# A change to a kernel

A Trainium2 kernel in raw Bass. Each change is traced through the code before it is run; then its result is given, and at the end why.

## The inputs

From the reference program:

~~~python
kernel_name = 'mk_audio_tower_d4_tok_audfeat512_r4_ff4e6c'
~~~

The reference program's inputs, by name, type and shape:

~~~text
x: float32 [16, 375, 128]
L0_tok_W: float32 [128, 640]
L0_tok_b: float32 [128]
L0_attn_w_qkv: float32 [1536, 128]
L0_attn_u_qkv: float32 [128]
L0_attn_sigma_qkv: float32 []
L0_attn_w_out: float32 [128, 512]
L0_attn_b_out: float32 [128]
L0_attn_u_out: float32 [512]
L0_attn_sigma_out: float32 []
L0_attn_temperature: float32 []
L0_ffn_weight: float32 [128, 128]
L1_attn_Wq: float32 [128, 128]
L1_attn_bq: float32 [128]
L1_attn_Wk: float32 [128, 128]
L1_attn_bk: float32 [128]
L1_attn_Wv: float32 [128, 128]
L1_attn_bv: float32 [128]
L1_attn_Wo: float32 [128, 128]
L1_attn_bo: float32 [128]
L1_attn_gamma: float32 [128]
L1_attn_beta: float32 [128]
L1_ffn_Wg: float32 [128, 8]
L1_ffn_W: float32 [8, 128, 512]
L1_ffn_V: float32 [8, 128, 512]
L1_ffn_W2: float32 [8, 512, 128]
L2_attn_w_q_u: float32 [128, 512]
L2_attn_w_k_u: float32 [128, 512]
L2_attn_w_v_u: float32 [128, 512]
L2_attn_w_q_c: float32 [128, 512]
L2_attn_w_k_c: float32 [128, 512]
L2_attn_w_v_c: float32 [128, 512]
L2_attn_w_out: float32 [512, 128]
L2_ffn_gamma: float32 [128]
L2_ffn_beta: float32 [128]
L2_ffn_Wd: float32 [64, 128, 128]
L2_ffn_spline_bases: float32 [64, 128, 16]
L2_ffn_spline_slopes: float32 [64, 128, 16]
L2_ffn_Wu: float32 [64, 128, 128]
L2_ffn_scale: float32 [64]
L3_attn_Wq: float32 [128, 128]
L3_attn_Wk: float32 [128, 128]
L3_attn_Wv: float32 [128, 128]
L3_attn_gn_weight: float32 [128]
L3_attn_gn_bias: float32 [128]
L3_ffn_router_w: float32 [128, 8]
L3_ffn_router_b: float32 [8]
L3_ffn_gate_up_proj: float32 [8, 128, 512]
L3_ffn_gate_up_proj_bias: float32 [8, 512]
L3_ffn_down_proj: float32 [8, 256, 128]
L3_ffn_down_proj_bias: float32 [8, 128]
~~~

## The kernel

This version passes the check below. Parts that the changes do not touch are left out, as marked.

~~~python
from contextlib import ExitStack
import numpy as np
import concourse.bass as bass
from concourse import mybir
F32 = mybir.dt.float32
BF16 = mybir.dt.bfloat16
I32 = mybir.dt.int32
U32 = mybir.dt.uint32
U8 = mybir.dt.uint8
ALU = mybir.AluOpType
ACT = mybir.ActivationFunctionType
AX = mybir.AxisListType
P = 128
NB = 16
TIN = 375
# ... lines 16 to 23 left out
EPS = 1e-5
# ... lines 25 to 28 left out
    def sb(name, shape, dt=F32):
        return ctx.enter_context(nc.sbuf_tensor(f"{prefix}_{name}", shape, dt))
# ... lines 31 to 49 left out
def tdnn_stage(nc, chip, dram):
    with ExitStack() as ctx:
        sb, sem = open_stage(nc, ctx, "tdnn")
        xT = sb("xT", [P, NB * TIN])
        wT = sb("wT", [P, TAPS, P])
        bias = sb("bias", [P, 1])
# ... lines 56 to 61 left out
        ROWS = NB // 4
        @block.sync
        def _(sp):
            sp.dma_start(wT[:, :, :], dram["tok_wT"]).then_inc(w_in, 16)
            sp.dma_start(bias[:, :], dram["tok_b"]).then_inc(w_in, 16)
            for q in range(4):
                part = slice(q * ROWS * TIN, (q + 1) * ROWS * TIN)
                sp.dma_start(xT[:, part], dram["xT"][:, part]).then_inc(x_in[q], 16)
# ... lines 70 to 89 left out
        def _(act):
            act.wait_ge(w_in, 32)
            act.preload_act_table(ACT.Exp)
            act.sem_inc(bank_free, 2)
            with act.Fori(0, NB // 2) as i:
                for j in range(2):
                    act.wait_ge(conv_done, 2 * i + j + 1)
                    nc.scalar.activation(chip.hT[:, 2 * i + j, 0:T], chip.bank[j][:, 0:T], ACT.Relu,
                                         bias=bias[:, 0:1]).then_inc(bank_free, 1)
# ... lines 99 to 103 left out
def norm_stage(nc, chip, name, src, dst, gamma=None, beta=None, add_to=None, centre=None, average=None, on_sync=None, between=None):
    with ExitStack() as ctx:
        sb, sem = open_stage(nc, ctx, name)
        W = 2 * CH
        N = NTOK // W
# ... lines 109 to 148 left out
        def _(act):
# ... lines 150 to 158 left out
            for n in range(N):
# ... lines 160 to 164 left out
                nc.scalar.activation(rstd[:, n % 2, :].rearrange("p (k c) -> p k c", k=2), var, ACT.Ln,
                                     bias=chip.eps[:, 0:1]).then_inc(logged, 1)
                act.wait_ge(logged, n + 1)
                nc.scalar.activation(rstd[:, n % 2, :], rstd[:, n % 2, :], ACT.Exp, scale=-0.5).then_inc(rooted, 1)
            act.preload_act_table(ACT.Exp)
        @block.vector
        def _(dve):
            for n in range(N):
# ... lines 173 to 176 left out
                part = dst[:, cols].rearrange("p (k c) -> p k c", k=2)
                root = rstd[:, n % 2, :].rearrange("p (k c) -> p k c", k=2)
                if add_to is None:
                    nc.vector.tensor_tensor(part, cen[n % 3], root, ALU.mult).then_inc(scaled, 1)
                else:
                    nc.vector.scalar_tensor_tensor(out=part, in0=cen[n % 3], scalar=gamma, in1=root, op0=ALU.mult,
# ... lines 183 to 187 left out
DH = 64
# ... lines 189 to 192 left out
def spectral_stage(nc, chip, dram):
    with ExitStack() as ctx:
        sb, sem = open_stage(nc, ctx, "sn")
# ... lines 196 to 207 left out
        part = sb("part", [P, 2])
# ... lines 209 to 242 left out
        def _(dve):
# ... lines 244 to 270 left out
            nc.vector.tensor_tensor(part[:, :], ratio[:, :], inv[:, :], ALU.mult).then_inc(dve_step, 1)
            dve.wait_ge(dve_step, 13)
            nc.vector.tensor_tensor(inv[:, :], part[:, :], root[:, :], ALU.add).then_inc(dve_step, 1)
# ... lines 274 to 277 left out
            nc.vector.tensor_tensor(part[:, 0:1], root[:, 0:1], temp[:, :], ALU.mult).then_inc(dve_step, 1)
            dve.wait_ge(dve_step, 16)
            nc.vector.tensor_scalar(chip.a0_wT[:, 0:INNER], chip.a0_wT[:, 0:INNER], part[:, 0:1], None,
# ... lines 281 to 291 left out
def attention0_stage(nc, chip, dram):
    with ExitStack() as ctx:
        sb, sem = open_stage(nc, ctx, "at0")
        RING = 6
# ... lines 296 to 320 left out
        S, TB = chip.pairs[0:2], chip.pairs[2]
# ... lines 322 to 326 left out
        def there(i, kind, off):
            return kind == "mid" or 0 <= i + off < NB
        def offset(name):
            return 1 if name in NEXT else -1 if name == "y" else 0
        def in_row(i):
            return [m for m in NAMES if there(i, "edge", offset(m))]
# ... lines 333 to 357 left out
        def _(pool):
# ... lines 359 to 361 left out
            def row(i, kind, par):
                for d in range(HALVES):
                    for k in range(2):
                        s = (2 * d + k - 2) % PSTEPS
                        back = 0 if d >= 1 else -1
                        if there(i, kind, back):
                            n = PSTEPS * (i + back) + s
                            pool.wait_ge(inv_done, n + 1)
                            for e in range(2):
                                prow = probs[:, s % RING, e, 0:T]
                                ins = nc.gpsimd.tensor_scalar(prow, prow, inverse[:, s % RING, e:e + 1], 1.0, ALU.mult,
                                                              ALU.mult)
                            ins.then_inc(probs_done, 1)
# ... lines 375 to 379 left out
        def _(pe):
            pe.wait_ge(pads, 1)
            def misc(i, kind, par, name):
                if not there(i, kind, offset(name)):
# ... lines 384 to 403 left out
            def scores(i, kind, s):
# ... lines 405 to 409 left out
                for e in range(2):
                    at = slice(DH * e, DH * e + DH)
                    mm = nc.tensor.matmul(S[s % 2][:, e, 0:T], qT[at, hp, t * P:(t + 1) * P], kT[at, hp, 0:T])
# ... lines 413 to 415 left out
            def turn(i, kind, d, k):
                s, back = late(d, k)
                if not there(i, kind, back):
# ... lines 419 to 423 left out
                for e in range(2):
                    for j in range(QT):
                        mm = nc.tensor.transpose(TB[:, e, j * P:(j + 1) * P], probs[:, s % RING, e, j * P:(j + 1) * P],
                                                 chip.ident[:, :])
                mm.then_inc(turned, 1)
            def weigh(i, kind, hp, back):
                if not there(i, kind, back):
# ... lines 431 to 445 left out
            def row(i, kind, par):
                for d in range(HALVES):
                    if there(i, kind, 0):
# ... lines 449 to 460 left out
        def _(act):
            def keep(i, kind, name):
                if name == "y" or not there(i, kind, offset(name)):
# ... lines 464 to 472 left out
            def exponent(i, s):
                for e in range(2):
# ... lines 475 to 477 left out
                    nc.scalar.activation(prow, prow, ACT.Exp, scale=-1.0, bias=negmax[:, s % RING, e:e + 1],
                                         accum_out=rowsum[:, s % RING, e:e + 1]).then_inc(exp_done, 1)
            def row(i, kind, par):
                for d in range(HALVES):
                    if there(i, kind, 0):
                        exponent(i, 2 * d)
                    keep(i, kind, MISC[d][0])
                    if there(i, kind, 0):
                        exponent(i, 2 * d + 1)
                    if d in PV_AT and there(i, kind, 0 if d >= 4 else -1):
# ... lines 488 to 495 left out
        def _(dve):
            def mask(i, s):
# ... lines 498 to 501 left out
                dve.sem_inc(scores_seen, 1)
# ... lines 503 to 506 left out
            def invert(i, kind, d, k):
                s = (2 * d + k - 2) % PSTEPS
                back = 0 if d >= 1 else -1
                if not there(i, kind, back):
# ... lines 511 to 514 left out
            def keep_turned(i, kind, d, k):
                s, back = late(d, k)
                if not there(i, kind, back):
# ... lines 518 to 523 left out
                nc.vector.tensor_copy(probsT[:, hp % 2, :, :, t * P:(t + 1) * P],
                                      TB[:, :, 0:TP].rearrange("p e (j q) -> p e j q", j=QT)).then_inc(turned_out, 1)
            def row(i, kind, par):
                for d in range(HALVES):
                    if there(i, kind, 0):
# ... lines 529 to 531 left out
                    if there(i, kind, 0):
                        mask(i, 2 * d + 1)
                    invert(i, kind, d, 1)
                    if d == 3 and there(i, kind, -1):
# ... lines 536 to 542 left out
def fp8_stage(nc, chip, dram, xn):
    with ExitStack() as ctx:
        sb, sem = open_stage(nc, ctx, "fp8")
# ... lines 546 to 552 left out
        scale = sb("scale", [P, 2])
# ... lines 554 to 584 left out
        def _(dve):
# ... lines 586 to 597 left out
            nc.vector.tensor_scalar(scale[:, :], inv[:, :], FP8_MAX, None, ALU.mult).then_inc(step, 1)
            dve.wait_ge(step, 3)
            nc.vector.reciprocal(unscale[:, :], scale[:, :]).then_inc(step, 1)
# ... lines 601 to 615 left out
            quantise(wq[:, :], chip.f0_w[:, :], scale[:, 1:2], t[:, 0, 0:P], m[:, 0, 0:P], w_ready, 0).then_inc(w_ready, 1)
# ... lines 617 to 624 left out
            for g in range(PIECES):
                cols = slice(g * W, (g + 1) * W)
                quantise(q[:, cols], xn[:, cols], scale[:, 0:1], t[:, g % 2, :], m[:, g % 2, :], step,
# ... lines 628 to 639 left out
def attention1_stage(nc, chip, dram, xn):
    with ExitStack() as ctx:
        sb, sem = open_stage(nc, ctx, "at1")
# ... lines 643 to 683 left out
        def there(i, kind, off):
            return kind == "mid" or 0 <= i + off < NB
        def in_row(i, kind):
            return [m for m in MISC if there(i, kind, OFFSET[m])]
# ... lines 688 to 709 left out
        def _(pool):
# ... lines 711 to 719 left out
            def row(i, kind, par):
# ... lines 721 to 723 left out
                if there(i, kind, 1):
# ... lines 725 to 737 left out
        def _(sp):
            def row(i, kind, par):
                if there(i, kind, -2):
# ... lines 741 to 748 left out
                if there(i, kind, 1):
# ... lines 750 to 765 left out
                if there(i, kind, -1):
# ... lines 767 to 778 left out
        def _(pe):
            pe.wait_ge(pads, 6)
            def turn(source, at):
                return nc.tensor.transpose(M[:, at * P:(at + 1) * P], source, chip.ident[:, :])
            def field(par, t, b, which):
                return qk[:, par, t, b, which, :, :].rearrange("p g c -> p (g c)")
            def misc(i, kind, par, name):
                if not there(i, kind, OFFSET[name]):
# ... lines 787 to 815 left out
            def direct(i, kind, par, s):
# ... lines 817 to 824 left out
                for e, g in enumerate(groups):
                    at = slice(32 * g, 32 * g + 32)
                    mm = nc.tensor.matmul(PAIR[2 * s % 3][:, e, 0:T], qT[at, par, b, t * P:(t + 1) * P],
                                          kT[at, par, b, 0:T])
                mm.then_inc(direct_done, 1)
            def turned(i, kind, par, s):
# ... lines 831 to 842 left out
                for e, g in enumerate(groups):
                    at = slice(32 * g, 32 * g + 32)
                    mm = nc.tensor.matmul(PAIR[(2 * s + 1) % 3][0:n, e, 0:T],
                                          kT[at, par if back == 0 else 1 - par, b, t * P:t * P + n], qmax[at, b, 0:T])
# ... lines 847 to 858 left out
            def row(i, kind, par):
                for s in range(STEPS):
                    if there(i, kind, 0):
# ... lines 862 to 864 left out
                    if s == 4 and there(i, kind, -1):
                        weigh(i, kind, par, 0)
                    if s == 10 and there(i, kind, -1):
                        weigh(i, kind, par, 1)
                    if there(i, kind, lagged(s)[2]):
# ... lines 870 to 874 left out
        def _(act):
            act.wait_ge(pads, 6)
            def keep(i, kind, par, name):
                if name not in ("q0", "q1", "k0", "k1", "max0", "max1", "ctx") or not there(i, kind, OFFSET[name]):
# ... lines 879 to 905 left out
            def row(i, kind, par):
                for s in range(STEPS):
                    for name in at_step(s)[:1]:
                        keep(i, kind, par, name)
                    if s == 4 and there(i, kind, -1):
                        keep_out(i, kind, 0)
                    if s == 10 and there(i, kind, -1):
                        keep_out(i, kind, 1)
                    if there(i, kind, lagged(s)[2]):
# ... lines 915 to 919 left out
        def _(dve):
            dve.wait_ge(pads, 6)
            def keep(i, kind, par, name):
                if name[:3] not in ("pro", "out", "y") or not there(i, kind, OFFSET[name]):
# ... lines 924 to 953 left out
            def row(i, kind, par):
                for s in range(STEPS):
                    if there(i, kind, 0):
# ... lines 957 to 962 left out
        sb, sem = open_stage(nc, ctx, name)
# ... lines 964 to 971 left out
QGELU = 1.702
PARTS = 3
# ... lines 974 to 979 left out
def dispatch_stage(nc, chip, name, xn, w_router, b_router, moe):
    with ExitStack() as ctx:
        sb, sem = open_stage(nc, ctx, name)
# ... lines 983 to 1001 left out
        before = sb("before", [P, PARTS])
# ... lines 1003 to 1066 left out
        def _(dve):
            at = [0]
            def then(ins):
                at[0] += 1
                ins.then_inc(step, 1)
                dve.wait_ge(step, at[0])
# ... lines 1073 to 1087 left out
            assert at[0] == ONE_DONE
# ... lines 1089 to 1092 left out
            assert at[0] == SCAN_DONE
# ... lines 1094 to 1116 left out
            assert at[0] == DIAG_DONE
            then(nc.vector.tensor_tensor(moe.weight[1][:, :], moe.weight[1][:, :], moe.weight[0][:, :], ALU.mult))
            first = at[0]
# ... lines 1120 to 1131 left out
def routed_stage(nc, chip, name, moe, F, biased):
    with ExitStack() as ctx:
        sb, sem = open_stage(nc, ctx, name)
        R = 4
# ... lines 1136 to 1165 left out
        y_done = sem("y_done")
        y_kept = sem("y_kept")
# ... lines 1168 to 1174 left out
        TB, TH, Y, CB = chip.bank[4], chip.bank[5], chip.bank[6], chip.bank[7]
# ... lines 1176 to 1207 left out
        def _(sp):
# ... lines 1209 to 1217 left out
            for n in range(MOE_BLOCKS + OUT_LAG):
                if n + R - 1 < MOE_BLOCKS:
                    load(n + R - 1)
                if n >= OUT_LAG:
                    m = n - OUT_LAG
                    sp.wait_ge(y_kept, m + 1)
                    sp.dma_start(chip.part_y[part_of(m)][rows_of(m), :], y[:, m % R, :]).then_inc(stored[m % R], 16)
        @block.tensor
        def _(pe):
            def turn(n):
# ... lines 1228 to 1230 left out
                nc.tensor.transpose(TB[:, 0:P], xs[:, n % R, :], chip.ident[:, :]).then_inc(turned, 1)
            def finish(n, expert):
                pe.wait_ge(hT_ready, n + 1)
                if n >= 1:
                    pe.wait_ge(y_kept, n)
                for f in range(F):
                    down = (chip.f3_wd if biased else chip.f1_w2)[:, bass.ds(expert, 1), f, :]
                    mm = nc.tensor.matmul(Y[:, 0:P], hT[:, n % 2, f * P:(f + 1) * P], down, start=(f == 0),
                                          stop=(f == F - 1))
                mm.then_inc(y_done, 1)
# ... lines 1241 to 1281 left out
        def _(act):
            act.preload_act_table(ACT.Silu)
            def keep_x(n):
# ... lines 1285 to 1287 left out
                nc.scalar.activation(xT[:, n % 2, :], TB[:, 0:P], ACT.Copy).then_inc(xT_ready, 1)
            def keep_hidden(n):
                act.wait_ge(hid_turned, n + 1)
                if n >= 2:
                    act.wait_ge(y_done, n - 1)
                nc.scalar.activation(hT[:, n % 2, :], TH[:, 0:W], ACT.Copy).then_inc(hT_ready, 1)
            def bend(n):
                if n >= 2:
                    act.wait_ge(hid_done, n - 1)
                if biased:
                    act.wait_ge(lin_done, n + 1)
                    nc.scalar.activation(silu[:, n % 2, :], lin[:, n % 2, 0:W], ACT.Silu,
                                         scale=QGELU).then_inc(silu_done, 1)
# ... lines 1301 to 1315 left out
        def _(dve):
            def keep_y(n, expert):
                dve.wait_ge(y_done, n + 1)
                if n >= R:
                    dve.wait_ge(stored[n % R], 16 * (n // R))
                if biased:
                    nc.vector.tensor_tensor(y[:, n % R, :], Y[:, 0:P], chip.f3_bdown[:, bass.ds(expert, 1), :].rearrange("p a c -> p (a c)"),
                                            ALU.add).then_inc(y_kept, 1)
                else:
                    nc.vector.tensor_copy(y[:, n % R, :], Y[:, 0:P]).then_inc(y_kept, 1)
# ... lines 1326 to 1405 left out
    chip.a2_w = {n: later("a2_" + n, [P, INNER]) for n in ("qu", "ku", "vu", "qc", "kc", "vc")}
    chip.a2_wo = later("a2_wo", [P, PAIRS, P])
    chip.look_mask = later("look_mask", [P, 2, P])
    chip.past_mask = later("past_mask", [P, 2, P])
    chip.future = later("future", [P, 2, P])
def attention2_stage(nc, chip, dram):
    with ExitStack() as ctx:
        sb, sem = open_stage(nc, ctx, "at2")
        NPAIR = NB * PAIRS
        STEPS = NPAIR * QT
        RING = 6
# ... lines 1417 to 1476 left out
        def part(p, t, N):
# ... lines 1478 to 1486 left out
        def _(pe):
# ... lines 1488 to 1514 left out
            for s in range(FIRST, LAST):
# ... lines 1516 to 1566 left out
                if turn_of(s):
# ... lines 1568 to 1573 left out
                    for e in range(2):
                        for j in range(u + 1):
                            mm = nc.tensor.transpose(ST[:, e, base + j * P:base + (j + 1) * P],
                                                     part(q, u, TP)[:, e, j * P:(j + 1) * P], chip.ident[:, :])
# ... lines 1578 to 1582 left out
        def _(act):
# ... lines 1584 to 1588 left out
            for s in range(FIRST, LAST):
                p, t = divmod(s, QT)
                if 0 <= s < STEPS:
# ... lines 1592 to 1594 left out
                    nc.scalar.activation(both[:, p % 2, t, :, near(t):CH], RAW[:, :, near(t):CH], ACT.Tanh,
                                         scale=0.5 * SCALE2).then_inc(look_bent, 1)
# ... lines 1597 to 1600 left out
                if 0 <= r < STEPS:
                    q, u = divmod(r, QT)
                    for e in range(2):
                        act.wait_ge(max_done, 2 * r + e + 1)
                        prow = part(q, u, (u + 1) * P)[:, e, :]
                        nc.scalar.activation(prow, prow, ACT.Exp, scale=-1.0, bias=negmax[:, r % RING, e:e + 1],
                                             accum_out=rowsum[:, r % RING, e:e + 1]).then_inc(exp_done, 1)
                r = s - 1
                if 0 <= r < STEPS:
# ... lines 1610 to 1613 left out
                    nc.scalar.activation(bent[:, r % 2, :, 0:(u + 1) * P], SU[:, :, 0:(u + 1) * P], ACT.Tanh,
                                         scale=-1.0).then_inc(tanh_done, 1)
# ... lines 1616 to 1619 left out
        def _(dve):
# ... lines 1621 to 1634 left out
            for s in range(FIRST, LAST):
# ... lines 1636 to 1643 left out
                if 0 <= r < STEPS:
                    q, u = divmod(r, QT)
                    N = (u + 1) * P
# ... lines 1647 to 1650 left out
                    dve.sem_inc(sc_seen, 1)
                    for e in range(2):
                        nc.vector.tensor_tensor_reduce(part(q, u, N)[:, e, :], ST[:, e, 0:N], bent[:, r % 2, e, 0:N],
# ... lines 1654 to 1671 left out
                if 0 <= r < STEPS:
                    u = r % QT
                    N = (u + 1) * P
# ... lines 1675 to 1684 left out
        def _(pool):
            for s in range(0, LAST):
# ... lines 1687 to 1692 left out
                if 0 <= r < STEPS:
                    q, u = divmod(r, QT)
                    pool.wait_ge(inv_done, r + 1)
                    for e in range(2):
                        prow = part(q, u, (u + 1) * P)[:, e, :]
                        ins = nc.gpsimd.tensor_scalar(prow, prow, inverse[:, r % RING, e:e + 1], 1.0, ALU.mult, ALU.mult)
                    ins.then_inc(probs_done, 1)
# ... lines 1700 to 1715 left out
def key_xpos_stage(nc, chip, kx):
    with ExitStack() as ctx:
        sb, sem = open_stage(nc, ctx, "kx")
        part = sb("part", [P, 2, TP])
# ... lines 1720 to 1735 left out
        def _(dve):
            dve.sem_inc(swapped, 2)
            with dve.Fori(0, NB // 2) as i:
                for j in range(2):
                    row = kx[:, bass.ds(2 * i + j, 1), :]
                    dve.wait_ge(done, 2 * i + j + 1)
                    nc.vector.tensor_tensor(part[:, j, :], A[j][:, 0:TP], chip.xcos[:, :], ALU.mult)
                    nc.vector.tensor_tensor(row, B[j][:, 0:TP], chip.xsin[:, :], ALU.mult).then_inc(swapped, 1)
                    dve.wait_ge(swapped, 2 * i + j + 3)
                    nc.vector.tensor_tensor(row, row, part[:, j, :], ALU.add).then_inc(added, 1)
def retention_stage(nc, chip, kx):
    with ExitStack() as ctx:
        sb, sem = open_stage(nc, ctx, "ret")
        GROUPS = 4
        part = sb("part", [P, 2, TP])
# ... lines 1751 to 1778 left out
        h_done = sem("h_done")
        block = ctx.enter_context(nc.Block())
        S = chip.psum[:, 0:GROUPS, :]
# ... lines 1782 to 1866 left out
        def _(act):
            act.preload_act_table(ACT.Silu)
            act.wait_ge(zeroed, 1)
            for b in range(NB):
                if b >= 2:
                    act.wait_ge(scores_done, QT * (b - 1))
                nc.scalar.activation(kT[:, b % 2, :], kx[:, b, :], ACT.Identity, scale=chip.a3_gnw[:, 0:1],
                                     bias=chip.a3_gnb[:, 0:1]).then_inc(k_ready, 1)
# ... lines 1875 to 1879 left out
                nc.scalar.activation(vdec[:, 0:2, :], VK[:, 0:2 * P].rearrange(per_tile, t=2), ACT.Copy,
                                     scale=chip.to_end[:, 0:1])
                nc.scalar.activation(vdec[:, 2, :], VK[:, 0:P], ACT.Copy, scale=chip.to_end[:, 1:2]).then_inc(v_ready, 1)
# ... lines 1883 to 1889 left out
                nc.scalar.activation(qpar[:, b % 2, 0, :], qs[:, b % 2, :], ACT.Copy, scale=chip.parity[:, 0:1])
                nc.scalar.activation(qpar[:, b % 2, 1, :], qs[:, b % 2, :], ACT.Copy,
                                     scale=chip.parity[:, 1:2]).then_inc(q_par, 1)
            act.preload_act_table(ACT.Exp)
        @block.vector
        def _(dve):
            def rotate(b):
                dve.wait_ge(q_done, b + 1)
                nc.vector.tensor_tensor(part[:, 0, :], QA[:, 0:TP], chip.xcos[:, :], ALU.mult).then_inc(q_rot, 1)
                nc.vector.tensor_tensor(part[:, 1, :], QB[:, 0:TP], chip.xsin[:, :], ALU.mult).then_inc(q_rot, 1)
# ... lines 1900 to 1902 left out
                nc.vector.tensor_tensor(q[:, b % 2, :], part[:, 0, :], part[:, 1, :], ALU.add).then_inc(q_rot, 1)
# ... lines 1904 to 1915 left out
            def finish(b):
# ... lines 1917 to 1920 left out
                nc.vector.scalar_tensor_tensor(out=hrow, in0=summed[:, :], scalar=0.0, in1=hrow, op0=ALU.max,
                                               op1=ALU.add).then_inc(h_done, 1)
# ... lines 1923 to 1933 left out
TILES = 64
CLUSTERS = 8
PER_CLUSTER = TILES // CLUSTERS
GRID = 16
ROW = 2 * P + 2 * GRID + 1
# ... lines 1939 to 1941 left out
def tile_norm_stage(nc, chip, src, dst, twice):
    with ExitStack() as ctx:
        sb, sem = open_stage(nc, ctx, "ln6")
        W = 2 * CH
        N = NTOK // W
# ... lines 1947 to 1996 left out
        def _(act):
# ... lines 1998 to 2005 left out
            for n in range(N):
# ... lines 2007 to 2011 left out
                nc.scalar.activation(rstd[:, n % 2, :].rearrange("p (k c) -> p k c", k=2), var, ACT.Ln,
                                     bias=chip.eps[:, 0:1]).then_inc(logged, 1)
                nc.scalar.activation(rstd2[:, n % 2, :].rearrange("p (k c) -> p k c", k=2), var, ACT.Ln,
                                     bias=chip.eps_squared[:, 0:1], scale=1.0 + EPS).then_inc(logged_twice, 1)
                act.wait_ge(logged, n + 1)
                nc.scalar.activation(rstd[:, n % 2, :], rstd[:, n % 2, :], ACT.Exp, scale=-0.5).then_inc(rooted, 1)
                act.wait_ge(logged_twice, n + 1)
                nc.scalar.activation(rstd2[:, n % 2, :], rstd2[:, n % 2, :], ACT.Exp,
                                     scale=-0.5).then_inc(rooted_twice, 1)
# ... lines 2021 to 2069 left out
def sort_stage(nc, chip, dram):
    with ExitStack() as ctx:
        sb, sem = open_stage(nc, ctx, "sort")
# ... lines 2073 to 2134 left out
        def _(dve):
            at = [0]
            def then(ins):
                at[0] += 1
                ins.then_inc(step, 1)
                dve.wait_ge(step, at[0])
# ... lines 2141 to 2157 left out
            assert at[0] == 6
# ... lines 2159 to 2166 left out
            assert at[0] == 11
# ... lines 2168 to 2171 left out
            assert at[0] == 15
            for g in range(RBANKS):
                tiles = slice(g * RB, (g + 1) * RB)
                dve.wait_ge(ranked, g + 1)
                nc.vector.tensor_tensor(key[:, tiles, :].rearrange("p n t -> p t n"),
                                        chip.bank[g][:, :].rearrange("p (t n) -> p t n", t=TILES),
                                        one[:, :, tiles], ALU.mult).then_inc(placed, 1)
            dve.wait_ge(placed, RBANKS)
            then(nc.vector.tensor_reduce(posf[:, :], key[:, :, :], AX.X, ALU.add))
            then(nc.vector.tensor_copy(chip.token_row[:, :], posf[:, :]))
            dve.wait_ge(spread, 1)
            then(nc.vector.tensor_scalar(chip.table_row[:, :], chip.bank[7][:, 0:P], float(P * P), chip.index[:, 0:1],
                                         ALU.mult, ALU.add))
CLEAR_ROWS = 8 * P
def scatter_stage(nc, chip, dram):
    with ExitStack() as ctx:
        sb, sem = open_stage(nc, ctx, "scat")
        xtok = sb("xtok", [P, NTILE, P])
        turned = sem("turned")
        kept = sem("kept")
        stored = sem("stored")
        block = ctx.enter_context(nc.Block())
        PER = CH // P
        @block.tensor
        def _(pe):
            for b in range(NTILE // PER):
                if b >= 8:
                    pe.wait_ge(kept, b - 7)
                for k in range(PER):
                    n = b * PER + k
                    mm = nc.tensor.transpose(chip.bank[b % 8][:, k * P:(k + 1) * P],
                                             chip.xf_flat[:, n * P:(n + 1) * P], chip.ident[:, :])
                mm.then_inc(turned, 1)
        @block.scalar
        def _(act):
            for b in range(NTILE // PER):
                act.wait_ge(turned, b + 1)
                nc.scalar.activation(xtok[:, b * PER:(b + 1) * PER, :],
                                     chip.bank[b % 8][:, :].rearrange("p (n c) -> p n c", n=PER),
                                     ACT.Copy).then_inc(kept, 1)
        @block.gpsimd
        def _(pool):
            pool.wait_ge(chip.cleared, chip.clear_count)
            for n in range(NTILE):
                pool.wait_ge(kept, n // PER + 1)
                nc.gpsimd.indirect_dma_start(
                    chip.sorted_x, bass.IndirectOffsetOnAxis(ap=chip.token_row[:, n:n + 1], axis=0),
                    xtok[:, n, :], None).then_inc(stored, 16)
            pool.wait_ge(stored, 16 * NTILE)
def spline_stage(nc, chip, dram):
    with ExitStack() as ctx:
        sb, sem = open_stage(nc, ctx, "spl")
        R = 4
# ... lines 2225 to 2234 stand in the diff
        turned = sem("turned")
        xsT_ready = sem("xsT_ready")
        h_done = sem("h_done")
        hn_ready = sem("hn_ready")
        line_done = sem("line_done")
        dve_line = sem("dve_line")
        part_done = sem("part_done")
        y_done = sem("y_done")
        y_kept = sem("y_kept")
        stored = [sem(f"stored{k}") for k in range(R)]
        block = ctx.enter_context(nc.Block())
        TB, H, Y = chip.bank[0], chip.bank[1], chip.bank[2:4]
        LOOPS = NBLK // R
        CELLS = GRID - 1
        SCL = 2 * P + 2 * GRID
        NACT = 9
        ORDER = list(range(NACT, GRID)) + list(range(1, NACT))
        @block.sync
        def _(sp):
            for k in range(R):
                sp.dma_start(xs[:, k, :], chip.sorted_x[k * P:(k + 1) * P, :]).then_inc(xs_in[k], 16)
            def store(i, k):
                n = R * i + k
                sp.wait_ge(y_kept, n + 3)
                sp.dma_start(chip.sorted_y[bass.ds(n * P, P), :], y[:, k, :]).then_inc(stored[k], 16)
            with sp.Fori(0, LOOPS - 1) as i:
                for k in range(R):
                    sp.wait_ge(turned, R * i + k + 1)
                    sp.dma_start(xs[:, k, :], chip.sorted_x[bass.ds((R * i + R + k) * P, P), :]).then_inc(xs_in[k], 16)
                    store(i, k)
            for k in range(R):
                store(LOOPS - 1, k)
            for k in range(R):
                sp.wait_ge(stored[k], 16 * LOOPS + 16)
        @block.gpsimd
        def _(pool):
            pool.wait_ge(chip.spl_kept, 16)
            for n in range(NBLK):
                if n >= R:
                    pool.wait_ge(y_kept, n - R + 3)
                nc.gpsimd.indirect_dma_start(
                    table[:, n % R, :], None, dram["tile_rows"],
                    bass.IndirectOffsetOnAxis(ap=chip.table_row[:, n:n + 1], axis=0)).then_inc(table_in[n % R], 16)
                nc.gpsimd.indirect_dma_start(
                    coef[:, n % R, :], None, chip.coef_rows,
                    bass.IndirectOffsetOnAxis(ap=chip.table_row[:, n:n + 1], axis=0)).then_inc(table_in[n % R], 16)
        def ahead(i, k):
            return (i, k + 1) if k + 1 < R else (i + 1, 0)
        def over_rings(eng, ring):
            ring(0, "first")
            with eng.Fori(1, LOOPS - 1) as i:
                ring(i, "mid")
            ring(LOOPS - 1, "last")
        def there(k, kind):
# ... lines 2289 to 2295 stand in the diff
                pe.wait_ge(xsT_ready, n + 1)
                nc.tensor.transpose(TB[:, 0:P], xs[:, k, :], chip.ident[:, :]).then_inc(turned, 1)
                pe.wait_ge(table_in[k], 32 * i + 32)
                pe.wait_ge(xsT_ready, n + 2)
# ... lines 2300 to 2318 stand in the diff
            act.preload_act_table(ACT.Sigmoid)
            act.sem_inc(xsT_ready, 1)
            act.sem_inc(hn_ready, 1)
            act.sem_inc(y_kept, 2)
            for k in range(R):
                act.sem_inc(stored[k], 16)
            def keep_input(i, k):
                act.wait_ge(turned, R * i + k + 1)
                nc.scalar.activation(xsT[:, k % 2, :], TB[:, 0:P], ACT.Copy).then_inc(xsT_ready, 1)
# ... lines 2328 to 2385 stand in the diff
    with ExitStack() as ctx:
        sb, sem = open_stage(nc, ctx, "uns")
        ytok = sb("ytok", [P, NTILE, P])
        fetched = [sem(f"fetched{k}") for k in range(NCH)]
        turned = sem("turned")
        residual = sem("residual")
        added = sem("added")
        block = ctx.enter_context(nc.Block())
        PER = CH // P
        @block.gpsimd
        def _(pool):
            for n in range(NTILE):
                nc.gpsimd.indirect_dma_start(
                    ytok[:, n, :], None, chip.sorted_y,
                    bass.IndirectOffsetOnAxis(ap=chip.token_row[:, n:n + 1], axis=0)).then_inc(fetched[n // PER], 16)
        @block.tensor
        def _(pe):
            for b in range(NCH):
                pe.wait_ge(fetched[b], 16 * PER)
                if b >= 8:
                    pe.wait_ge(added, b - 7)
                for k in range(PER):
                    mm = nc.tensor.transpose(chip.bank[b % 8][:, k * P:(k + 1) * P], ytok[:, b * PER + k, :],
                                             chip.ident[:, :])
                mm.then_inc(turned, 1)
        @block.vector
        def _(dve):
            nc.vector.tensor_tensor(h, h, xn, ALU.add).then_inc(residual, 1)
            dve.wait_ge(residual, 1)
            for b in range(NCH):
                cols = slice(b * CH, (b + 1) * CH)
                dve.wait_ge(turned, b + 1)
                nc.vector.tensor_tensor(h[:, cols], chip.bank[b % 8][:, :], h[:, cols], ALU.add).then_inc(added, 1)
def tiles_layer(nc, chip, dram, h, xn):
    with ExitStack() as ctx:
        chip.sorted_x = chip.scratch_x
        chip.sorted_y = chip.scratch_y
        chip.token_row = ctx.enter_context(nc.sbuf_tensor("token_row", [P, NTILE], U32))
        chip.table_row = ctx.enter_context(nc.sbuf_tensor("table_row", [P, P], U32))
        with ExitStack() as front:
            chip.xfT = front.enter_context(nc.sbuf_tensor("xfT", [P, NB, TP], F32))
            chip.xf_flat = chip.xfT[:, :, :].rearrange("p b t -> p (b t)")
            with ExitStack() as signs:
                chip.in_sigs = signs.enter_context(nc.sbuf_tensor("in_sigs", [P, NTOK], BF16))
                chip.sigs = signs.enter_context(nc.sbuf_tensor("sigs", [P, SIGS], BF16))
# ... lines 2431 to 2440 left out
def declare_resident(chip, resident):
    chip.shut = resident("shut", [P, 2 * P + T])
    chip.ones_row = resident("ones_row", [1, P])
    chip.f0_w = resident("f0_w", [P, P])
    chip.a1_w = resident("a1_w", [P, RPT, 3, D1])
    chip.a1_b = resident("a1_b", [P, RPT, 3, D1])
    chip.a1_wo = resident("a1_wo", [P, P])
    chip.a1_bo = resident("a1_bo", [P, 1])
    chip.a1_gamma = resident("a1_gamma", [P, 1])
    chip.a1_beta = resident("a1_beta", [P, 1])
    chip.minus_g = resident("minus_g", [P, GRID])
    chip.tile_bias32 = resident("tile_bias32", [1, PER_BANK * SIGS])
    chip.eps_squared = resident("eps_squared", [P, 1])
    chip.expert_rank = resident("expert_rank", [P, E8])
    chip.not_before32 = resident("not_before32", [P, P])
    chip.multiples = resident("multiples", [P, NTILE])
    chip.index = resident("index", [P, 1])
    chip.part_first = resident("part_first", [P, PARTS * E8])
    chip.part_base = resident("part_base", [P, 2, PARTS * E8])
    chip.part_shift = resident("part_shift", [P, 2])
    chip.f1_wg = resident("f1_wg", [P, E8])
    chip.f3_wr = resident("f3_wr", [P, E8])
    chip.f3_br = resident("f3_br", [P, E8])
    chip.moe = chip.ctx.enter_context(chip.nc.sbuf_tensor("moe", [P, 3, E8, 512], F32))
    chip.f1_w, chip.f1_v = chip.moe[:, 0], chip.moe[:, 1]
    chip.f1_w2 = chip.moe[:, 2].rearrange("p e (f n) -> p e f n", f=4)
    chip.f3_gate, chip.f3_up = chip.moe[:, 0, :, 0:256], chip.moe[:, 0, :, 256:512]
    chip.f3_blin, chip.f3_bdown = chip.moe[:, 2], chip.moe[:, 1, :, 256:384]
    chip.f3_wd = chip.moe[:, 1, :, 0:256].rearrange("p e (f n) -> p e f n", f=2)
def declare_layer0(chip, resident):
    chip.a0_wT = resident("a0_wT", [P, 3 * INNER])
    chip.a0_w = resident("a0_w", [P, 3 * INNER // P, P])
    chip.a0_u = resident("a0_u", [P, 1])
    chip.a0_woT = resident("a0_woT", [P, INNER // P, P])
    chip.a0_wo = resident("a0_wo", [P, INNER])
    chip.a0_uo = resident("a0_uo", [P, INNER // P])
    chip.a0_sigma = resident("a0_sigma", [P, 2])
    chip.a0_temp = resident("a0_temp", [P, 1])
    chip.a0_bo = resident("a0_bo", [P, 1])
def declare_layer3(chip, later):
    chip.f2_gamma = later("f2_gamma", [P, 1])
    chip.f2_beta = later("f2_beta", [P, 1])
    chip.ones_col = later("ones_col", [P, 1])
    chip.a3_wk = later("a3_wk", [P, 2, P])
    chip.a3_wq = later("a3_wq", [P, 2, P])
    chip.a3_wv = later("a3_wv", [P, P])
    chip.a3_gnw = later("a3_gnw", [P, 1])
    chip.a3_gnb = later("a3_gnb", [P, 1])
    chip.xcos = later("xcos", [P, TP])
    chip.xsin = later("xsin", [P, TP])
    chip.from_start = later("from_start", [P, TP])
    chip.to_end = later("to_end", [P, 2])
    chip.parity = later("parity", [P, 2])
    chip.own_block = later("own_block", [P, P])
    chip.decay = later("decay", [P, P])
    chip.group_centre = later("group_centre", [P, P])
    chip.group_average = later("group_average", [P, P])
def load_tile_constants(nc, sp, chip, dram):
    rows = dram["tile_rows"].rearrange("(t p) c -> p t c", p=P)
    sp.dma_start(chip.spl_raw[:, :, :], rows[:, :, 2 * P:2 * P + 2 * GRID]).then_inc(chip.spl_raw_in, 16)
# ... lines 2501 to 2503 left out
def make_tile_constants(nc, dve, chip, n):
    base, slope = chip.spl_raw[:, :, 0:GRID], chip.spl_raw[:, :, GRID:2 * GRID]
    dslope, dicept = chip.spl_coef[:, :, 0:GRID], chip.spl_coef[:, :, GRID:2 * GRID]
    made = chip.spl_made
    if n == 2:
        dve.wait_ge(chip.spl_raw_in, 16)
        nc.vector.tensor_tensor(dslope, slope, chip.minus_g[:, :].unsqueeze(1).broadcast_to([P, TILES, GRID]),
                                ALU.mult).then_inc(made, 1)
    if n == 3:
        dve.wait_ge(made, 1)
        nc.vector.tensor_tensor(base, dslope, base, ALU.add).then_inc(made, 1)
        nc.vector.tensor_scalar(slope, slope, float(GRID), None, ALU.mult).then_inc(made, 1)
    if n == 4:
        dve.wait_ge(made, 3)
        nc.vector.tensor_copy(dslope[:, :, 0:1], slope[:, :, 0:1]).then_inc(made, 1)
        nc.vector.tensor_tensor(dslope[:, :, 1:GRID], slope[:, :, 1:GRID], slope[:, :, 0:GRID - 1],
                                ALU.subtract).then_inc(made, 1)
    if n == 5:
        nc.vector.tensor_copy(dicept[:, :, 0:1], base[:, :, 0:1]).then_inc(made, 1)
        nc.vector.tensor_tensor(dicept[:, :, 1:GRID], base[:, :, 1:GRID], base[:, :, 0:GRID - 1],
# ... lines 2524 to 2534 left out
def run_layers(nc, chip, dram, h, xn):
    with ExitStack() as ctx:
        tiles = declare_into(nc, ctx, chip, declare_layer0)
        chip.a0_count = 16 * len(tiles)
# ... lines 2539 to 2547 left out
    with ExitStack() as ctx:
        def tile(name, shape):
            return ctx.enter_context(nc.sbuf_tensor("tile_" + name, shape, F32))
        chip.spl_raw = tile("raw", [P, TILES, 2 * GRID])
        chip.spl_coef = tile("coef", [P, TILES, 2 * GRID])
        chip.tile_wd = tile("wd", [P, TILES, P])
# ... lines 2554 to 2561 left out
        chip.a2_count = 16 * len(tiles)
        load_stage(nc, chip, dram, tiles, chip.a2_in, experts=True)
# ... lines 2564 to 2567 left out
        chip.a3_count = 16 * len(tiles)
# ... lines 2569 to 2593 left out
def load_stage(nc, chip, dram, tiles, landed, experts=False):
# ... lines 2595 to 2613 left out
def xpos_tables():
    pos = np.arange(TP, dtype=np.float32)
    chan = np.arange(0, P, 2, dtype=np.float32)
    scale = (((chan + np.float32(0.4 * P)) / np.float32(1.4 * P))[:, None] ** (pos / np.float32(512.0))[None, :])
    inv_freq = np.float32(1.0) / np.float32(10000.0) ** (np.arange(P // 2, dtype=np.float32) / np.float32(P // 2))
    angle = inv_freq[:, None] * pos[None, :]
    cos = np.repeat(np.cos(angle) * scale, 2, axis=0).astype(np.float32)
    sin = np.repeat(np.sin(angle) * scale, 2, axis=0).astype(np.float32)
    sin[0::2] *= -1
    return cos, sin
def lay_out(inputs):
# ... lines 2625 to 2654 left out
    part = np.arange(PARTS * E8)
    d["part_first"] = np.broadcast_to((part % E8 != 0).astype(np.float32), (P, PARTS * E8))
    bases = np.array([part_starts(part_blocks(sizes)) for sizes in (FIRST_PARTS, LAST_PARTS)])
    d["part_base"] = np.broadcast_to(bases[:, part // E8].astype(np.float32), (P, 2, PARTS * E8))
# ... lines 2659 to 2703 left out
    ahead = -np.concatenate([np.arange(TILES), np.arange(CLUSTERS)]).astype(np.float32)
    d["tile_bias32"] = np.tile(ahead, PER_BANK).reshape(1, PER_BANK * SIGS)
    d["minus_g"] = np.broadcast_to(-np.arange(GRID, dtype=np.float32), (P, GRID))
# ... lines 2707 to 2711 left out
def build(nc, dram, out):
    STAGE_SEMAPHORES.clear()
    with ExitStack() as ctx:
        chip = Chip()
        chip.nc, chip.ctx = nc, ctx
        chip.f1_in = ctx.enter_context(nc.semaphore("f1_in"))
        chip.a0_in = ctx.enter_context(nc.semaphore("a0_in"))
        chip.a2_in = ctx.enter_context(nc.semaphore("a2_in"))
        chip.a3_in = ctx.enter_context(nc.semaphore("a3_in"))
        chip.f3_in = ctx.enter_context(nc.semaphore("f3_in"))
        chip.cleared = ctx.enter_context(nc.semaphore("cleared"))
        chip.tile_wd_in = ctx.enter_context(nc.semaphore("tile_wd_in"))
        chip.tile_summed = ctx.enter_context(nc.semaphore("tile_summed"))
        chip.tile_sums = ctx.enter_context(nc.sbuf_tensor("tile_sums", [P, SIGS], F32))
        chip.spl_raw_in = ctx.enter_context(nc.semaphore("spl_raw_in"))
        chip.spl_made = ctx.enter_context(nc.semaphore("spl_made"))
        chip.spl_kept = ctx.enter_context(nc.semaphore("spl_kept"))
        chip.coef_rows = nc.dram_tensor("coef_rows", (TILES * P, 2 * GRID), F32, kind="Internal").ap()
        chip.scattered = [ctx.enter_context(nc.semaphore(f"scattered{h}")) for h in range(PARTS)]
        chip.fetched = [ctx.enter_context(nc.semaphore(f"fetched{g}")) for g in range(NCH)]
        chip.clear_count = 16 * (sum(PART_ROWS) + NBLK * P) // CLEAR_ROWS
        chip.hT = ctx.enter_context(nc.sbuf_tensor("hT", [P, NB, TP], F32))
# ... lines 2734 to 2782 left out
~~~

## The check

Each version is built for the chip and then run in the instruction-level simulator with its race detector on. The run must end, and the outputs must be finite and agree with the reference within bounds. A version can fail by a data race, a semaphore race, a deadlock, NaN or inf, wrong values, a read of memory that it has not written, or a refusal by the build. The simulator fills memory that was never written with NaN and refuses most reads of bytes that still belong to an earlier tile. The race detector takes semaphore waits and drains, with what follows from them, as order. Queue order serves between TensorE's matmuls and transposes, except in the row-tile case below; on another engine it does not order a compute instruction's write after an earlier compute instruction's read, whatever the distance. It also counts as data races, when nothing orders them, two engines on one PSUM bank and 32-partition quadrant, reads included; two matmuls from different row tiles of one tiling mode into one bank and quadrant; and two Pool instructions in which different Q7 cores both read or both write the same 16 partitions, the cores being counted from each operand's start partition. A wait on an engine's compute instruction covers its earlier compute instructions. Most reads of SBUF or PSUM bytes last written under another tensor's name are refused, padding included.

## Change 1, to the kernel above

~~~diff
--- before.py
+++ after.py
@@ -2225,10 +2225,10 @@
         xs = sb("xs", [P, R, P])
         table = sb("table", [P, R, ROW])
         xsT = sb("xsT", [P, 2, P])
-        hn = sb("hn", [P, 2, P])
+        hn = sb("hn", [P, 2, 2, P])
         coef = sb("coef", [P, R, 2 * GRID])
-        line = sb("line", [P, 2, GRID, P])
-        part = sb("part", [P, 2, GRID, P])
+        line = sb("line", [P, 2, GRID, 2, P])
+        part = sb("part", [P, 2, GRID, 2, P])
         y = sb("y", [P, R, P])
         xs_in = [sem(f"xs_in{k}") for k in range(R)]
         table_in = [sem(f"table_in{k}") for k in range(R)]
@@ -2289,7 +2289,7 @@
             return k + 1 < R or kind != "last"
         @block.tensor
         def _(pe):
-            pe.sem_inc(y_done, 2)
+            pe.sem_inc(y_done, 4)
             def hidden(i, k):
                 n = R * i + k
                 pe.wait_ge(xs_in[k], 16 * i + 16)
@@ -2300,19 +2300,25 @@
                 pe.wait_ge(hn_ready, n + 1)
                 nc.tensor.matmul(H[:, 0:P], table[:, k, 0:P], xsT[:, k % 2, :]).then_inc(h_done, 1)
             def ring(i, kind):
-                for k in range(R):
-                    n = R * i + k
-                    if there(k, kind):
-                        hidden(*ahead(i, k))
-                    pe.wait_ge(y_kept, n + 1)
+                for k in range(0, R, 2):
+                    n, m = R * i + k, 2 * i + k // 2
+                    if there(k + 1, kind):
+                        hidden(*ahead(i, k + 1))
+                    for e in range(2):
+                        pe.wait_ge(y_kept, n + e + 1)
                     for at, g in enumerate(ORDER):
-                        pe.wait_ge(part_done, CELLS * n + at + 1 + 2 * CELLS)
-                        nc.tensor.matmul(Y[k % 2][:, 0:P], part[:, k % 2, g, :], table[:, k, P:2 * P],
-                                         start=(at == 0), stop=False)
-                    pe.wait_ge(line_done, NACT * n + 1)
-                    nc.tensor.matmul(Y[k % 2][:, 0:P], part[:, k % 2, 0, :], table[:, k, P:2 * P], start=False,
-                                     stop=True).then_inc(y_done, 1)
+                        pe.wait_ge(part_done, CELLS * m + at + 1 + 2 * CELLS)
+                        for e in range(2):
+                            nc.tensor.matmul(Y[e][:, 0:P], part[:, k // 2, g, e, :], table[:, k + e, P:2 * P],
+                                             start=(at == 0), stop=False)
+                        if at == CELLS // 2 and there(k + 1, kind):
+                            hidden(i, k + 3) if k == 0 else hidden(i + 1, 1)
+                    for e in range(2):
+                        pe.wait_ge(line_done, NACT * (n + e) + 1)
+                        nc.tensor.matmul(Y[e][:, 0:P], part[:, k // 2, 0, e, :], table[:, k + e, P:2 * P], start=False,
+                                         stop=True).then_inc(y_done, 1)
             hidden(0, 0)
+            hidden(0, 1)
             over_rings(pe, ring)
         @block.scalar
         def _(act):
@@ -2328,58 +2334,70 @@
             def hidden(i, k):
                 n = R * i + k
                 act.wait_ge(h_done, n + 1)
-                act.wait_ge(part_done, CELLS * n + CELLS)
-                nc.scalar.activation(hn[:, k % 2, :], H[:, 0:P], ACT.Sigmoid).then_inc(hn_ready, 1)
+                act.wait_ge(part_done, CELLS * (2 * i + k // 2) + CELLS)
+                nc.scalar.activation(hn[:, k // 2, k % 2, :], H[:, 0:P], ACT.Sigmoid).then_inc(hn_ready, 1)
             def scale_result(i, k):
                 n = R * i + k
-                act.wait_ge(y_done, n + 3)
+                act.wait_ge(y_done, n + 5)
                 act.wait_ge(stored[k], 16 * i + 16)
                 nc.scalar.activation(y[:, k, :], Y[k % 2][:, 0:P], ACT.Copy,
                                      scale=table[:, k, SCL:SCL + 1]).then_inc(y_kept, 1)
             def ring(i, kind):
-                for k in range(R):
-                    n = R * i + k
-                    act.wait_ge(table_in[k], 32 * i + 32)
-                    act.wait_ge(hn_ready, n + 2)
-                    act.wait_ge(y_done, n + 1)
-                    act.wait_ge(part_done, CELLS * n + CELLS)
-                    for g in range(NACT):
-                        if g == NACT // 2 and there(k, kind):
-                            keep_input(*ahead(i, k))
-                        to = part if g == 0 else line
-                        nc.scalar.activation(to[:, k % 2, g, :], hn[:, k % 2, :], ACT.Identity,
-                                             scale=coef[:, k, g:g + 1],
-                                             bias=coef[:, k, GRID + g:GRID + g + 1]).then_inc(line_done, 1)
-                    if there(k, kind):
-                        hidden(*ahead(i, k))
+                for k in range(0, R, 2):
+                    n, m = R * i + k, 2 * i + k // 2
+                    more = there(k + 1, kind)
+                    at = (i, k + 2) if k == 0 else (i + 1, 0)
+                    act.wait_ge(y_done, 2 * m + 2)
+                    act.wait_ge(part_done, CELLS * m + CELLS)
+                    for e in range(2):
+                        act.wait_ge(table_in[k + e], 32 * i + 32)
+                        act.wait_ge(hn_ready, n + e + 2)
+                        for g in range(NACT):
+                            if e == 0 and g == NACT // 2 and more:
+                                keep_input(*at)
+                            to = part if g == 0 else line
+                            nc.scalar.activation(to[:, k // 2, g, e, :], hn[:, k // 2, e, :], ACT.Identity,
+                                                 scale=coef[:, k + e, g:g + 1],
+                                                 bias=coef[:, k + e, GRID + g:GRID + g + 1]).then_inc(line_done, 1)
+                    if more:
+                        hidden(*at)
+                        keep_input(at[0], at[1] + 1)
                     if k > 0:
-                        scale_result(i, k - 1)
+                        scale_result(i, 0)
+                        scale_result(i, 1)
                     elif kind != "first":
+                        scale_result(i - 1, R - 2)
                         scale_result(i - 1, R - 1)
+                    if more:
+                        hidden(at[0], at[1] + 1)
             keep_input(0, 0)
             hidden(0, 0)
+            keep_input(0, 1)
+            hidden(0, 1)
             over_rings(act, ring)
+            scale_result(LOOPS - 1, R - 2)
             scale_result(LOOPS - 1, R - 1)
             act.preload_act_table(ACT.Exp)
         @block.vector
         def _(dve):
             dve.sem_inc(part_done, 2 * CELLS)
             def ring(i, kind):
-                for k in range(R):
-                    n, j = R * i + k, k % 2
-                    dve.wait_ge(table_in[k], 32 * i + 32)
-                    dve.wait_ge(hn_ready, n + 2)
-                    for g in range(NACT, GRID):
-                        ins = nc.vector.tensor_scalar(line[:, j, g, :], hn[:, j, :], coef[:, k, g:g + 1],
-                                                      coef[:, k, GRID + g:GRID + g + 1], ALU.mult, ALU.add)
-                    ins.then_inc(dve_line, 1)
-                    dve.wait_ge(y_done, n + 1)
-                    dve.wait_ge(dve_line, n + 1)
+                for k in range(0, R, 2):
+                    n, m, j = R * i + k, 2 * i + k // 2, k // 2
+                    for e in range(2):
+                        dve.wait_ge(table_in[k + e], 32 * i + 32)
+                        dve.wait_ge(hn_ready, n + e + 2)
+                        for g in range(NACT, GRID):
+                            ins = nc.vector.tensor_scalar(line[:, j, g, e, :], hn[:, j, e, :], coef[:, k + e, g:g + 1],
+                                                          coef[:, k + e, GRID + g:GRID + g + 1], ALU.mult, ALU.add)
+                        ins.then_inc(dve_line, 1)
+                    dve.wait_ge(y_done, 2 * m + 2)
+                    dve.wait_ge(dve_line, n + 2)
                     for g in ORDER:
                         if g < NACT:
-                            dve.wait_ge(line_done, NACT * n + g + 1)
-                        nc.vector.scalar_tensor_tensor(out=part[:, j, g, :], in0=hn[:, j, :], scalar=g / GRID,
-                                                       in1=line[:, j, g, :], op0=ALU.is_ge,
+                            dve.wait_ge(line_done, NACT * (n + 1) + g + 1)
+                        nc.vector.scalar_tensor_tensor(out=part[:, j, g, :, :], in0=hn[:, j, :, :], scalar=g / GRID,
+                                                       in1=line[:, j, g, :, :], op0=ALU.is_ge,
                                                        op1=ALU.mult).then_inc(part_done, 1)
             over_rings(dve, ring)
 def unsort_stage(nc, chip, dram, h, xn):
~~~

### Trace

1. The diff, hunk by hunk.
   - Buffers: `hn` becomes [P,2,2,P]; `line` and `part` become [P,2,GRID,2,P], one slot per pair of blocks.
   - PE start: `sem_inc(y_done, 2)` becomes 4.
   - PE `ring`: it walks pairs, `hidden` for the next pair is issued at the head and at `at == CELLS // 2`, products go to `Y[0]` and `Y[1]`, and the `part_done` wait uses pair index m. A `hidden(0, 1)` is added before the rings.
   - ACT: `hidden` indexes `hn` by pair, `scale_result` waits `n + 5`, and `ring` makes two blocks of lines, then runs `hidden`, `keep_input`, two `scale_result` and another `hidden`.
   - DVE: lines for two blocks, then one masked product per g over both.
   - The sync and Pool queues are untouched.

2. Space. `hn` grows from 1 to 2 KiB per partition, and `line` and `part` from 16 to 32 KiB each, so growth is 33 KiB. The tensors live beside them are partly declared in omitted lines, so the total cannot be formed and gives no finding.

3. Do the new operands suit their engines? `out=part[:, j, g, :, :]`, `hn[:, j, :, :]` and `line[:, j, g, :, :]` are all [P,2,128] in SBUF and share partition 0. The scalar `g / GRID` is an immediate. The two matmuls write `Y[0]` and `Y[1]`, banks 2 and 3, 128 columns each, with `start=(at == 0)` once per bank. These are legal and the open groups lie in different banks.

4. Is `part` complete before PE reads it? `part_done` begins at 2*CELLS = 30 and gains 16 - 1 = 15 per pair, since ORDER holds 7 + 8 = 15 entries. PE waits `CELLS * m + at + 1 + 2 * CELLS`: for m=0, at=0 this is 31, the first product. For m=1, at=0 it is 46, after 15 + 1 products. The counts match. `line_done` gains 9 per block; the product for g waits `NACT * (n + 1) + g + 1`, which for n=0, g=1 is 11, the second block's g=1 line. That also covers the first block's lines.

5. Is slot reuse guarded? `y_done` begins at 4 and each pair adds 2. ACT and DVE wait `2 * m + 2`. For m=2 that is 6, so pair 0 has been multiplied, and pair 0 used the same slot k//2 = 0. For m=0 and 1 the waits 2 and 4 pass. `scale_result` for n=0 waits 5, the first product; for n=1 waits 6. These close.

6. First trip of the look-ahead, ring 0 "first", k=0. PE has done `hidden(0,0)` and `hidden(0,1)`. It issues `hidden(*ahead(0, 1))` = (0,2). Transpose 2 needs `xsT_ready` 3; the start value is 1 and `keep_input` of blocks 0 and 1 brings it to 3. `xs_in[2]` and `table_in[2]` need 16 and 32; the opening sync loads and Pool trips n=0..3, which have no `y_kept` wait, supply both. ACT keeps input 2 after four lines, then runs `hidden(0,2)` and `keep_input(0,3)`. PE transposes block 3 at at=7, after `part_done` reaches 38. DVE's products there need g up to 1, whose lines ACT has issued before `hidden(0,2)`. No block here. With k=0 and kind "first", ACT issues no `scale_result`, so `y_kept` stays at its start value of 2. PE finishes the pair and `y_done` reaches 6.

7. Ring 0, k=2, m=1. PE begins with `hidden(*ahead(0, 3))` = (1,0), so n=4. It waits `xs_in[0]` at 32. Sync: for i=0, k=0 it waits `turned` 1 and issues the xs load for block 4, which supplies it. Transpose 4 runs once `xsT_ready` is 5. Then comes `pe.wait_ge(table_in[k], 32 * i + 32)`, which is `table_in[0]` ≥ 64.

8. Who brings `table_in[0]` to 64? Only Pool's trip n=4, whose two indirect DMAs follow
   `pool.wait_ge(y_kept, n - R + 3)`, which is `y_kept` ≥ 3. The start value is 2 from `act.sem_inc(y_kept, 2)`, so one `scale_result`, that of block 0, must finish.

9. Where is `scale_result` of block 0 issued? In ACT ring 0, k=2, the order is: lines for blocks 2 and 3 with `keep_input(1,0)` inside, then `if more: hidden(*at)` with `at = (1, 0)`, then `keep_input(1, 1)`, and only then `scale_result(i, 0)`. Does anything skip `hidden`? `more = there(3, "first")` is `k + 1 < R or kind != "last"`, which is true. So ACT stands at `act.wait_ge(h_done, n + 1)` = 5.

10. Can `h_done` reach 5 otherwise? It is raised by the H matmul, once per block. Blocks 0 to 3 give 4; the fifth is block 4's matmul, which PE holds behind `table_in[0]` ≥ 64. The cycle is: ACT waits for the PE matmul, PE for Pool's gather, Pool for `y_kept` 3, and `y_kept` for ACT's later instruction. Each queue takes its waits in order, so none can pass. In the earlier version `hidden(1,0)` came at k=3, after `scale_result(0,0)` at k=1, so `y_kept` was already past 3.

11. Does a second chain agree? ACT's `keep_input(1,1)` needs `turned` 6, hence `xs_in[1]` ≥ 32. Sync issues that load only after `store(0, 0)`, which waits `y_kept` ≥ 3. `scale_result(0,0)` stands after this `keep_input` too. This is an independent cycle of the same kind.

12. Weighing. The pair counts and slot guards in steps 4 and 5 hold, and space stays open. The cycle of step 10 arises on the first ring for every timing, before any sorted output of this stage is stored. The forecast is a hang, with ACT at `h_done` 5, PE at `table_in[0]` 64, and Pool and sync at `y_kept` 3.

Verdict before the run: it deadlocks (chance of passing: 3 in 100).

### Result

The version deadlocked.

~~~text
DeadlockException: Deadlock detected!
simulate(): machine quiescent with 5 timeline(s) still parked — deadlock:
  Core 0: ACT waits for PE, PE waits for PL, PL waits for ACT.
  The program has branches, so an instruction said to be still to come may never run.
  Core 0: ACT is stuck at I-35365 (EventSemaphore, just before kernel.py:2338): spl_h_done (Sem177) is 4 and must be >= 5. PE I-34850 (Matmult, kernel.py:2301) would add 1, but comes 1 instruction after I-34849, where PE is stuck; 7 more instructions would add to it.
  Core 0: PE is stuck at I-34849 (EventSemaphore, just before kernel.py:2301): spl_table_in0 (Sem175) is 32 and must be >= 64. PL I-34009 (DMACopy, kernel.py:2275) would add 16, but comes 1 instruction after I-34008, where PL is stuck; 53 more instructions would add to it.
  Core 0: PL is stuck at I-34008 (RegisterMove, just before kernel.py:2275): spl_y_kept (Sem196) is 2 and must be >= 3. ACT I-35371 (Activation, kernel.py:2343) would add 1, but comes 4 instructions after I-35365, where ACT is stuck; 11 more instructions would add to it.
  Core 0: SP is stuck at I-51228 (FusedRegOps, just before kernel.py:2259): spl_y_kept (Sem196) is 2 and must be >= 3. ACT I-35371 (Activation, kernel.py:2343) would add 1, but comes 4 instructions after I-35365, where ACT is stuck; 11 more instructions would add to it.
  ... the rest is left out
~~~

## Trying a fix

Step 10 found it: ACT waits for `spl_h_done` 5 (has 4), PE for `spl_table_in0` 64 (has 32), Pool for `spl_y_kept` 3 (has 2). Step 11's `keep_input` cycle is the same slip. Both `scale_result` calls must precede `hidden(*at)` and the second `keep_input`.

~~~diff
--- before.py
+++ after.py
@@ -2360,7 +2360,4 @@
                                                  scale=coef[:, k + e, g:g + 1],
                                                  bias=coef[:, k + e, GRID + g:GRID + g + 1]).then_inc(line_done, 1)
-                    if more:
-                        hidden(*at)
-                        keep_input(at[0], at[1] + 1)
                     if k > 0:
                         scale_result(i, 0)
@@ -2370,4 +2367,6 @@
                         scale_result(i - 1, R - 1)
                     if more:
+                        hidden(*at)
+                        keep_input(at[0], at[1] + 1)
                         hidden(at[0], at[1] + 1)
             keep_input(0, 0)
~~~

For pair m, scaling pair m-1 needs only products that PE finishes before its look-ahead. It then releases Pool's gathers, sync's next loads and PE's `y_kept` waits `n + 1` and `n + 2`, so both `hidden` calls and `keep_input` can proceed. The earlier `keep_input(*at)` needs only stores of pair m-2. No count or tensor size changes. The remaining risk is a race in the paired slots that the hang hid; the printed waits appear to cover them. Chance of passing: 90 in 100.

The patched version passed the check.

The run confirms that the moved block closes the deadlock and that no race lay behind it; it was not run on a chip. The patch cures the fault and keeps the pairing. ACT's `hidden(*at)` no longer runs ahead of the scalings. The cause's "must" is too wide: block n+2's table needs the first scaling only, while the second has to precede the second `keep_input`, through `pe.wait_ge(y_kept, n + e + 1)`. The forecast's "only products" omits `act.wait_ge(stored[k], 16 * i + 16)`. Its "only stores of pair m-2" omits the products of pair m-1, which PE finishes before it turns the block that `keep_input(*at)` waits for.

## Why change 1 failed

The deciding rule is in the code: each engine meets its waits in program order, so a release placed after a wait that depends on it never comes. Before the change the look-ahead was one block and each block was scaled one block late, which left the four slots room to spare. The change made both a pair, over the same four slots. A chip would hang on the same semaphore values (not run).

The trace in hindsight. The forecast of a hang was right, and steps 7 to 10 decided it, down to the parked values. Step 11's second chain, `keep_input(1, 1)` behind the load that follows `store(0, 0)`, was not reached by ACT; the message confirms only SP's wait. The patched version orders both scalings before that call too, so its pass does not test the chain alone. The slot guards of steps 4 and 5 hold in the patched version. Step 2's doubt over space is settled: the build took the 33 KiB growth, since the program was simulated.

To carry over. When a change deepens look-ahead or delays the release of a ring slot without lengthening the ring, take, for each slot, the first block that reuses it and check that the release it needs precedes, in the releasing engine's own program order, every wait that depends on that block's load into the slot.
